# A change to a kernel

A Trainium2 kernel in Tile for eight cores. Each change is traced through the code before it is run; then its result is given, and at the end why.

## The inputs

From the reference program:

~~~python
kernel_name = 'mk_xattn_seq_d2_seqx_r2_97a2a7'
~~~

The reference program's inputs, by name, type and shape, before any split over the cores:

~~~text
x: bfloat16 [8, 512, 640]
ctx_2048: bfloat16 [8, 77, 1024]
fside_S_0: bfloat16 [512]
L0_xattn_Wq: bfloat16 [640, 640]
L0_xattn_Wk: bfloat16 [640, 1024]
L0_xattn_Wv: bfloat16 [640, 1024]
L0_xattn_Wk_ip: bfloat16 [640, 1024]
L0_xattn_Wv_ip: bfloat16 [640, 1024]
L0_xattn_Wo: bfloat16 [640, 640]
L0_xattn_bo: bfloat16 [640]
L1_xattn_W_q: bfloat16 [640, 640]
L1_xattn_W_k: bfloat16 [1024, 640]
L1_xattn_W_v: bfloat16 [1024, 640]
L1_xattn_W_k_ip: bfloat16 [1024, 640]
L1_xattn_W_v_ip: bfloat16 [1024, 640]
L1_xattn_W_out: bfloat16 [640, 640]
L1_xattn_b_out: bfloat16 [640]
~~~

## The kernel

This version passes the check below.

~~~python
from contextlib import ExitStack
import numpy as np
import ml_dtypes
from concourse import bass, mybir
from concourse.libnrt import PhysicalAddress, get_dma_mask_from_physical, logical_to_physical_core_id
C8 = ("core_a", "core_b", "hbm")
BF = mybir.dt.bfloat16
F32 = mybir.dt.float32
ACT = mybir.ActivationFunctionType
ALU = mybir.AluOpType
AX = mybir.AxisListType
T0, T1, NIP = 77, 73, 4
SCALE = 1.0 / float(np.sqrt(32.0))
def input_shard_spec():
    return {"x": (C8, None, None), "ctx_2048": (C8, None, None)}
class Order:
    HOP = 70.0
    def __init__(self, slots, events):
        self.free = {k: [0.0] * n for k, n in slots.items()}
        self.eng = {"D": 0.0, "A": 0.0, "P": 0.0}
        self.ev = dict(events)
        self.pe = 0.0
        self.streams = []
    def add(self, prio, gen):
        st = {"prio": prio, "gen": gen, "ready": self.pe, "n": len(self.streams)}
        self.streams.append(st)
        st["req"] = next(gen, None)
    def start_of(self, st):
        r = st["req"]
        if any(e not in self.ev for e in r.get("needs", ())):
            return None
        t = max([self.pe, st["ready"]] + [self.ev[e] for e in r.get("needs", ())])
        for tag, n in r.get("acq", {}).items():
            f = sorted(self.free[tag])
            if len(f) < n:
                return None
            t = max(t, f[n - 1])
        return t
    def run(self):
        while True:
            live = [s_ for s_ in self.streams if s_["req"] is not None]
            if not live:
                return
            cand = [(self.start_of(s_), s_) for s_ in live]
            cand = [(t, s_) for t, s_ in cand if t is not None]
            assert cand, "no stream can go on"
            first = min(t for t, _ in cand)
            t, st = min(((t, s_) for t, s_ in cand if t <= first + 60.0), key=lambda c: (c[1]["prio"], c[0], c[1]["n"]))
            r = st["req"]
            for tag, n in r.get("acq", {}).items():
                self.free[tag].sort()
                del self.free[tag][:n]
            end = t + r["pe"] * 1.13
            if r["pe"] > 0:
                self.pe = end
            picks = []
            done = end
            for e, dur in r.get("post", ()):
                if e == "E":
                    e = min("DA", key=lambda q: max(self.eng[q], done))
                picks.append(e)
                done = max(done + self.HOP, self.eng[e]) + dur
                self.eng[e] = done
            par = done
            for e, dur in r.get("par", ()):
                if e == "E":
                    e = min("DA", key=lambda q: max(self.eng[q], end))
                picks.append(e)
                fin = max(end + self.HOP, self.eng[e]) + dur
                self.eng[e] = fin
                par = max(par, fin)
            done = par + self.HOP if picks else end
            for tag, n in r.get("rel", {}).items():
                self.free[tag] += [done] * n
            if "sets" in r:
                self.ev[r["sets"]] = done
            st["ready"] = done if r.get("sync") else end
            try:
                st["req"] = st["gen"].send(picks)
            except StopIteration:
                st["req"] = None
def rq(pe, **kw):
    return dict(pe=float(pe), **kw)
def dve(n):
    return 65 + n / 0.96
def act(n):
    return 55 + n / 1.2
def kernel(tc, ins, outs):
    nc = tc.nc
    out = outs[0]
    x, ctx = ins["x"], ins["ctx_2048"]
    pid = nc.partition_id()
    bf = ml_dtypes.bfloat16
    ident_np = np.eye(128, dtype=np.float32).astype(bf)
    sel_np = np.zeros((128, 5, 80), np.float32)
    for j in range(4):
        for i in range(5):
            sel_np[32 * j + i, i, :] = -1.0
    dmask_np = np.zeros((128, 4), np.float32)
    for n in range(4):
        dmask_np[73 + n, n] = 1.0
    ident_d = nc.inline_tensor(ident_np, name="c_ident")
    sel_d = nc.inline_tensor(sel_np.astype(bf).reshape(128, 400), name="c_sel")
    dmask_d = nc.inline_tensor(dmask_np, name="c_dmask")
    with (
        tc.sbuf_pool(name="w", bufs=1) as wp,
        tc.sbuf_pool(name="act", bufs=1) as ap,
        tc.psum_pool(name="ps", bufs=1) as pp,
    ):
        rr = [0]
        def evac(o, i, eng=None):
            if eng is None:
                eng = rr[0] % 2
                rr[0] += 1
            if eng in (0, "D"):
                nc.vector.tensor_copy(out=o, in_=i)
            else:
                nc.scalar.copy(out=o, in_=i)
        def ps_st(shape, dt, name):
            return pp.tile(shape, dt, name=name, tag="st", bufs=4)
        def ps_g(shape, dt, name):
            return pp.tile(shape, dt, name=name, tag="g", bufs=4)
        dma = nc.sync.dma_start
        ident = wp.tile([128, 128], BF, name="ident")
        dma(out=ident[:], in_=ident_d[:, :])
        x_n = wp.tile([128, 4, 640], BF, name="x_n")
        for h in range(2):
            dma(
                out=x_n[:, 2 * h : 2 * h + 2, :],
                in_=x[0, 256 * h : 256 * (h + 1), :].rearrange("(t p) c -> p t c", p=128),
            )
        misc = wp.tile([9, 128], BF, name="misc")
        nc.gpsimd.dma_start(out=misc[0:5, :], in_=ins["L0_xattn_bo"].rearrange("(m p) -> m p", p=128))
        nc.gpsimd.dma_start(out=misc[5:9, :], in_=ins["fside_S_0"].rearrange("(m p) -> m p", p=128))
        sel = wp.tile([128, 5, 80], BF, name="sel")
        nc.gpsimd.dma_start(out=sel[:].rearrange("p a b -> p (a b)"), in_=sel_d[:, :])
        dmask = wp.tile([128, 4], F32, name="dmask")
        nc.gpsimd.dma_start(out=dmask[:], in_=dmask_d[:, :])
        def load_l0(name, cols):
            ts = []
            for r in range(5):
                t = wp.tile([128, cols], BF, name=f"n_{name}{r}", tag="wst", bufs=12)
                dma(out=t[:], in_=ins[name][128 * r : 128 * (r + 1), :])
                ts.append(t)
            return ts
        wq_n = load_l0("L0_xattn_Wq", 640)
        ctx_n = wp.tile([T0, 1024], BF, name="ctx_n")
        dma(out=ctx_n[:], in_=ctx[0])
        wk_n = load_l0("L0_xattn_Wk", 1024)
        wv_n = load_l0("L0_xattn_Wv", 1024)
        wo_n = load_l0("L0_xattn_Wo", 640)
        def load_l1(name, ch, pieces):
            t = wp.tile([128, ch, 640], BF, name=f"w_{name}", tag={"L1_xattn_W_k_ip": "big2", "L1_xattn_W_v_ip": "big3"}.get(name, name))
            v = ins[name].rearrange("(k p) c -> p k c", p=128)
            st = ch // pieces
            for a in range(pieces):
                e = ch if a == pieces - 1 else (a + 1) * st
                dma(out=t[:, a * st : e, :], in_=v[:, a * st : e, :])
            return t
        wk1 = load_l1("L1_xattn_W_k", 8, 2)
        wq1 = load_l1("L1_xattn_W_q", 5, 1)
        wv1 = load_l1("L1_xattn_W_v", 8, 2)
        wkip = load_l1("L1_xattn_W_k_ip", 8, 2)
        wvip = load_l1("L1_xattn_W_v_ip", 8, 2)
        wout = load_l1("L1_xattn_W_out", 5, 1)
        VO = wp.tile([81, 640], BF, name="VO")
        dma(out=VO[80:81, :], in_=ins["L1_xattn_b_out"][:].unsqueeze(0))
        nc.scalar.preload_act_table_set("natural_log_exp_and_others")
        KBD0 = wp.tile([128, 5, 4, T0], BF, name="KBD0")
        nc.gpsimd.memset(KBD0[:], 0.0)
        mnat = [wp.tile([128, 2, 4, 32], BF, name=f"mnat{h}") for h in range(2)]
        for h in range(2):
            nc.gpsimd.memset(mnat[h][:], 0.0)
        V0 = wp.tile([T0, 20, 33], BF, name="V0")
        nc.gpsimd.memset(V0[:, :, 32:33], 1.0)
        KBD1 = wp.tile([128, 5, 4, T1], BF, name="KBD1")
        nc.gpsimd.memset(KBD1[:], 0.0)
        KIPBD = wp.tile([128, 5, 4, NIP], BF, name="KIPBD")
        nc.gpsimd.memset(KIPBD[:], 0.0)
        VBT = wp.tile([128, 5, 20, NIP], BF, name="VBT")
        nc.gpsimd.memset(VBT[:], 0.0)
        V1 = wp.tile([T1, 20, 37], BF, name="V1")
        nc.gpsimd.memset(V1[:, :, 32:33], 1.0)
        ones = wp.tile([128, 80], F32, name="ones")
        nc.gpsimd.memset(ones[:], 1.0)
        ones_b = wp.tile([128, 1], BF, name="ones_b")
        nc.gpsimd.memset(ones_b[:], 1.0)
        pips = [ap.tile([128, 81], BF, name=f"pip{t}") for t in range(4)]
        for t in range(4):
            nc.gpsimd.memset(pips[t][:, 80:81], 1.0)
        warm = wp.tile([128, 512], BF, name="warm")
        nc.vector.memset(warm[:], 0.0)
        ctxT = wp.tile([128, 8, 80], BF, name="ctxT")
        miscT = wp.tile([128, 9], F32, name="miscT")
        xT = wp.tile([128, 5, 512], BF, name="xT")
        x1T = wp.tile([128, 5, 512], BF, name="x1T")
        G1, S1 = {"g": 1}, {"st": 1}
        def tr_ctx():
            e_ = yield rq(450, acq=G1, rel=G1, post=[("E", dve(616))], needs=["ctx"], sets="ctxT")
            p = ps_g([128, 8, 80], BF, "p_ctx")
            for e in range(8):
                nc.tensor.transpose(out=p[:, e, :T0], in_=ctx_n[:, 128 * e : 128 * (e + 1)], identity=ident[:T0, :T0])
            evac(ctxT[:, :, :T0], p[:, :, :T0], e_[0])
            e_ = yield rq(60, acq=G1, rel=G1, post=[("E", 80)], sets="misc")
            pm = ps_g([128, 16], BF, "p_misc")
            nc.tensor.transpose(out=pm[:, :9], in_=misc[:], identity=ident[:9, :9])
            evac(miscT[:], pm[:, :9], e_[0])
        def tr_x(h):
            for t in (2 * h, 2 * h + 1):
                e_ = yield rq(320, acq=S1, rel=S1, post=[("E", dve(640))], needs=[f"x{h}"], sets=f"xT{t}")
                p = ps_st([128, 5, 128], BF, "p_x")
                for c in range(5):
                    nc.tensor.transpose(out=p[:, c, :], in_=x_n[:, t, 128 * c : 128 * (c + 1)], identity=ident[:])
                evac(xT[:, :, 128 * t : 128 * (t + 1)], p[:], e_[0])
        def wtrans(ns, ch, wt, name, tag="st", eng="E"):
            for r in range(5):
                e_ = yield rq(
                    60 * ch,
                    acq={tag: 1},
                    rel={tag: 1},
                    post=[(eng, dve(128 * ch))],
                    needs=[f"{name}{r}"],
                    sets=f"{name}T{r}",
                )
                p = (ps_st if tag == "st" else ps_g)([128, ch, 128], BF, "p_" + name)
                for c in range(ch):
                    nc.tensor.transpose(out=p[:, c, :], in_=ns[r][:, 128 * c : 128 * (c + 1)], identity=ident[:])
                evac(wt[:, :, 128 * r : 128 * (r + 1)], p[:], e_[0])
        def qproj(w, src, h, qT, needs, name, wname=None):
            for m0 in (0, 2, 4):
                n = min(2, 5 - m0)
                for mi in range(n):
                    m = m0 + mi
                    last = mi == n - 1
                    e_ = yield rq(
                        580,
                        acq=G1 if mi == 0 else {},
                        rel=G1 if last else {},
                        post=[("A", act(256 * n))] if last else [],
                        needs=needs + ([f"{wname}{m}"] if wname else []),
                        **({"sets": name} if last and m0 == 4 else {}),
                    )
                    if mi == 0:
                        p = ps_g([128, 2, 256], F32, "p_q")
                    for k in range(5):
                        nc.tensor.matmul(
                            out=p[:, mi, :],
                            lhsT=w[:, k, 128 * m : 128 * (m + 1)],
                            rhs=src[:, k, 256 * h : 256 * (h + 1)],
                            start=k == 0,
                            stop=k == 4,
                        )
                evac(qT[:, m0 : m0 + n, :], p[:, :n, :], 1)
        def rsqrt(o, i):
            nc.scalar.activation(out=o, in_=i, func=ACT.Ln)
            nc.scalar.activation(out=o, in_=o, func=ACT.Exp, scale=-0.5)
        def kproj(w, tok, kT, needs, name, KBD=None, wname=None, bd=None):
            t0, t1 = tok
            T = t1 - t0
            for i in range(5):
                last = i == 4
                e_ = yield rq(
                    8 * max(28, T * 0.45),
                    acq=G1 if i == 0 else {},
                    rel=G1 if last else {},
                    post=([("E", dve(5 * T))] if last else []),
                    par=([(e, dve(5 * T)) for e in "DADA"] if last and KBD is not None else []),
                    needs=needs + ([f"{wname}{i}"] if wname else []),
                    **({"sets": name} if last else {}),
                )
                if i == 0:
                    p = ps_g([128, 5, T], F32, "p_k")
                for e in range(8):
                    nc.tensor.matmul(
                        out=p[:, i, :],
                        lhsT=w[:, e, 128 * i : 128 * (i + 1)],
                        rhs=ctxT[:, e, t0:t1],
                        start=e == 0,
                        stop=e == 7,
                    )
            if KBD is not None:
                for j in range(4):
                    evac(KBD[32 * j : 32 * (j + 1), :, j, :], p[32 * j : 32 * (j + 1)], j % 2)
            evac(kT[:], p[:], e_[0])
            if bd is not None:
                yield rq(0, needs=[name], post=[("P", 4 * (66 + 13 * T) if bd is not VBT else 1800)], sets=name + "bd")
                for j in range(4):
                    if bd is VBT:
                        for i in range(5):
                            nc.gpsimd.tensor_copy(
                                out=VBT[32 * j : 32 * (j + 1), i, 4 * i + j, :], in_=kT[32 * j : 32 * (j + 1), i, :]
                            )
                    else:
                        nc.gpsimd.tensor_copy(out=bd[32 * j : 32 * (j + 1), :, j, :], in_=kT[32 * j : 32 * (j + 1), :, :])
        def vnat(vT, T, V, need, name):
            yield rq(320, acq=G1, rel=G1, post=[("A", act(640))], needs=[need], sets=name)
            p = ps_g([128, 5, 128], BF, "p_v")
            for i in range(5):
                nc.tensor.transpose(out=p[:T, i, :], in_=vT[:, i, :], identity=ident[:])
            evac(V[:, :, 0:32], p[:T].rearrange("t i (j d) -> t (i j) d", d=32), 1)
        def maxes(qT, KBD, T, h, needs, mT, name):
            m = mnat[h]
            for t in range(2):
                for i in range(5):
                    yield rq(
                        4 * T * 0.45,
                        acq=G1,
                        rel=G1,
                        post=[("D", dve(4 * T))],
                        needs=needs,
                        sync=(t == 1 and i == 4),
                    )
                    p = ps_g([128, 4, T], F32, "p_nat")
                    nc.tensor.matmul(
                        out=p[:],
                        lhsT=qT[:, i, 128 * t : 128 * (t + 1)],
                        rhs=KBD[:, i, :, :],
                        start=True,
                        stop=True,
                    )
                    nc.vector.tensor_reduce(out=m[:, t, :, i], in_=p[:], axis=AX.X, op=ALU.max)
            yield rq(130, acq=G1, rel=G1, post=[("A", act(256))], sets=name)
            p = ps_g([128, 2, 128], BF, "p_mT")
            for t in range(2):
                nc.tensor.transpose(out=p[:, t, :], in_=m[:, t].rearrange("p j k -> p (j k)"), identity=ident[:])
            evac(mT[:], p[:].rearrange("p t s -> p (t s)"), 1)
        def probs(qT, kT, mT, T, pt, need, name):
            for i0 in (0, 2, 4):
                n = min(2, 5 - i0)
                yield rq(
                    250 * n,
                    acq={"st": 4},
                    rel={"st": 4},
                    post=[("A", act(256 * n))] * 4,
                    needs=[need],
                    **({"sets": name} if i0 == 4 else {}),
                )
                sts = [ps_st([128, 2, 256], F32, "p_st") for _ in range(4)]
                for ii in range(n):
                    for j in range(4):
                        nc.tensor.matmul(
                            out=sts[j][:T, ii, :],
                            lhsT=kT[32 * j : 32 * (j + 1), i0 + ii, :T],
                            rhs=qT[32 * j : 32 * (j + 1), i0 + ii, :],
                            start=True,
                            stop=False,
                            tile_position=(32 * j, 0),
                        )
                    for j in range(4):
                        nc.tensor.matmul(
                            out=sts[j][:T, ii, :],
                            lhsT=sel[32 * j : 32 * (j + 1), i0 + ii, :T],
                            rhs=mT[32 * j : 32 * (j + 1), :],
                            start=False,
                            stop=True,
                            tile_position=(32 * j, 0),
                        )
                for j in range(4):
                    nc.scalar.activation(
                        out=pt[:T, i0 : i0 + n, j, :], in_=sts[j][:T, :n, :], func=ACT.Exp, scale=SCALE
                    )
        def pvs_of(pt, V, W, T, t, at, pvs, needs):
            for b in range(2):
                post = [("D", 127.0), ("D", dve(320))]
                if pvs is not None:
                    post.append(("A", act(50)))
                yield rq(10 * 33, acq=G1, rel=G1, post=post, needs=needs)
                pv = ps_g([128, 10, W], F32, "p_pv")
                for q in range(10):
                    hd = 10 * b + q
                    i, j = divmod(hd, 4)
                    nc.tensor.matmul(
                        out=pv[:, q, :],
                        lhsT=pt[:T, i, j, 128 * t : 128 * (t + 1)],
                        rhs=V[:, hd, :],
                        start=True,
                        stop=True,
                    )
                rs = ap.tile([128, 10], F32, name="rs", tag="rs", bufs=4)
                nc.vector.reciprocal(out=rs[:], in_=pv[:, :, 32])
                nc.vector.tensor_tensor(
                    out=at[:, b], in0=pv[:, :, 0:32], in1=rs[:].unsqueeze(2).broadcast_to([128, 10, 32]), op=ALU.mult
                )
                if pvs is not None:
                    nc.scalar.copy(out=pvs[:, 10 * b : 10 * (b + 1), :], in_=pv[:, :, 32:37])
        def attnT(at, t, aT, name, needs=()):
            e_ = yield rq(320, acq=G1, rel=G1, post=[("E", dve(640))], sets=name, needs=list(needs))
            p = ps_g([128, 5, 128], BF, "p_aT")
            af = at[:].rearrange("p b q d -> p (b q d)")
            for c in range(5):
                nc.tensor.transpose(out=p[:, c, :], in_=af[:, 128 * c : 128 * (c + 1)], identity=ident[:])
            evac(aT[:, :, 128 * t : 128 * (t + 1)], p[:], e_[0])
        def at_tile():
            return ap.tile([128, 2, 10, 32], BF, name="attn", tag="attn", bufs=4)
        def attn0(pt, t, h, aT):
            at = at_tile()
            yield from pvs_of(pt, V0, 33, T0, t, at, None, [f"pt0{h}", "V0"])
            yield rq(0, post=[("D", 1)], sync=True)
            yield from attnT(at, t, aT, f"aT0{h}{t}")
        def outproj0(aT, h, woT, on_act):
            for m in range(5):
                yield rq(
                    700 if on_act else 580,
                    acq=G1,
                    rel=G1,
                    post=[("A", 150 + 213)] if on_act else [("D", dve(256))],
                    needs=[f"aT0{h}0", f"aT0{h}1", f"woT{m}", "misc"],
                    **({"sets": f"x1T{h}"} if m == 4 else {}),
                )
                p = ps_g([128, 256], F32, "p_o")
                for k in range(5):
                    nc.tensor.matmul(
                        out=p[:],
                        lhsT=woT[:, k, 128 * m : 128 * (m + 1)],
                        rhs=aT[:, k, :],
                        start=k == 0,
                        stop=k == 4 and not on_act,
                    )
                o = x1T[:, m, 256 * h : 256 * (h + 1)]
                res = xT[:, m, 256 * h : 256 * (h + 1)]
                if on_act:
                    nc.tensor.matmul(out=p[:], lhsT=ident[:], rhs=res, start=False, stop=True)
                    nc.scalar.activation(out=o, in_=p[:], func=ACT.Identity, bias=miscT[:, m : m + 1])
                else:
                    nc.vector.scalar_tensor_tensor(
                        out=o, in0=p[:], scalar=miscT[:, m : m + 1], in1=res, op0=ALU.add, op1=ALU.add
                    )
        G = wp.tile([T0, T0], F32, name="G")
        Gb = wp.tile([T1, T1], BF, name="Gb")
        def gram():
            yield rq(280, acq=G1, rel=G1, post=[("D", dve(80)), ("D", 90)], needs=["ctxT"], sets="gd")
            pg = ps_g([128, 80], F32, "p_G")
            for e in range(8):
                nc.tensor.matmul(out=pg[:T0, :T0], lhsT=ctxT[:, e, :T0], rhs=ctxT[:, e, :T0], start=e == 0, stop=e == 7)
            evac(G[:], pg[:T0, :T0], 0)
            nc.gpsimd.tensor_copy(out=Gb[:], in_=G[:T1, :T1])
            gd = wp.tile([T0, NIP], F32, name="gd")
            nc.vector.tensor_tensor(out=gd[:], in0=G[:, T1:T0], in1=dmask[:T0, :], op=ALU.mult)
            yield rq(
                40, acq=G1, rel=G1, post=[("D", 80), ("A", 70), ("A", 70), ("D", 80), ("P", 300)], needs=["gd"], sets="gip"
            )
            pr = ps_g([128, NIP], F32, "p_r")
            nc.tensor.matmul(out=pr[:T0, :], lhsT=ones[:T0, :T0], rhs=gd[:], start=True, stop=True)
            rn = wp.tile([T0, NIP], F32, name="rn")
            nc.vector.tensor_scalar(out=rn[:], in0=pr[:T0, :], scalar1=1e-24, scalar2=None, op0=ALU.max)
            rn2 = wp.tile([T0, NIP], F32, name="rn2")
            rsqrt(rn2[:], rn[:])
            gip = wp.tile([T1, NIP], BF, name="gip")
            nc.vector.tensor_tensor(out=gip[:], in0=G[:T1, T1:T0], in1=rn2[:T1, :], op=ALU.mult)
            nc.gpsimd.tensor_copy(out=V1[:, :, 33:37], in_=gip[:].unsqueeze(1).broadcast_to([T1, 20, NIP]))
        def vo_prod():
            for c0, c1 in ((0, 384), (384, 640)):
                yield rq(
                    5 * (c1 - c0) * 0.45,
                    acq=G1,
                    rel=G1,
                    post=[("A", act(c1 - c0))],
                    needs=["vipTbd", "Lout"],
                    sets="VO",
                )
                pvo = ps_g([128, 512], F32, "p_vo")
                for k in range(5):
                    nc.tensor.matmul(
                        out=pvo[:80, : c1 - c0],
                        lhsT=VBT[:, k].rearrange("p a n -> p (a n)"),
                        rhs=wout[:, k, c0:c1],
                        start=k == 0,
                        stop=k == 4,
                    )
                evac(VO[:80, c0:c1], pvo[:80, : c1 - c0], 1)
        o_sb = [wp.tile([128, 640], BF, name=f"o{t}") for t in range(4)]
        def gprod(pt, tt, pgp, on_pool):
            h, t = divmod(tt, 2)
            for i in range(5):
                pool = i in on_pool
                yield rq(
                    235,
                    acq=S1,
                    rel=S1,
                    post=([("A", act(512))] + ([("D", dve(256))] if tt > 1 else [])) if pool else [("D", dve(512))],
                    needs=[f"pt1{h}", "gd"],
                    **({"sets": f"pgp{tt}"} if i == 4 else {}),
                )
                p = ps_st([128, 4, 128], F32, "p_gp")
                src = pt[:T1, i, :, 128 * t : 128 * (t + 1)]
                nc.tensor.matmul(out=p[:T1], lhsT=Gb[:], rhs=src, start=True, stop=True)
                if pool:
                    mul = nc.gpsimd.tensor_tensor if tt < 2 else nc.vector.tensor_tensor
                    gs = ap.tile([T1, 4, 128], BF, name="gs", tag="gs", bufs=2)
                    nc.scalar.copy(out=gs[:], in_=p[:T1])
                    mul(out=pgp[:, i], in0=gs[:], in1=src, op=ALU.mult)
                else:
                    nc.vector.tensor_tensor(out=pgp[:, i], in0=p[:T1], in1=src, op=ALU.mult)
        def small(shape, name):
            return ap.tile(shape, F32, name=name, tag=name, bufs=2)
        def ipweights(qT, pgp, pvs, tt):
            h, t = divmod(tt, 2)
            yield rq(
                750,
                acq=G1,
                rel=G1,
                needs=[f"pgp{tt}", "kipTbd"],
                post=[("D", 200), ("A", 80), ("A", 80), ("D", 150), ("D", 150)],
            )
            sm = ps_g([128, 100], F32, "p_sm")
            for i in range(5):
                nc.tensor.matmul(
                    out=sm[:, 16 * i : 16 * (i + 1)],
                    lhsT=qT[:, i, 128 * t : 128 * (t + 1)],
                    rhs=KIPBD[:, i].rearrange("p j n -> p (j n)"),
                    start=True,
                    stop=True,
                )
            for hd in range(20):
                i, j = divmod(hd, 4)
                nc.tensor.matmul(
                    out=sm[:, 80 + hd : 81 + hd], lhsT=pgp[:, i, j, :], rhs=ones_b[:T1, :], start=True, stop=True
                )
            z = small([128, 20], "z")
            nc.vector.scalar_tensor_tensor(
                out=z[:], in0=pvs[:, :, 0], scalar=1e-24, in1=pvs[:, :, 0], op0=ALU.mult, op1=ALU.mult
            )
            z2 = small([128, 20], "z2")
            nc.vector.tensor_tensor(out=z2[:], in0=sm[:, 80:100], in1=z[:], op=ALU.max)
            r = small([128, 20], "r")
            rsqrt(r[:], z2[:])
            f = small([128, 20, NIP], "f")
            nc.vector.tensor_tensor(
                out=f[:], in0=pvs[:, :, 1:5], in1=r[:].unsqueeze(2).broadcast_to([128, 20, NIP]), op=ALU.mult
            )
            f2 = small([128, 20, NIP], "f2")
            nc.vector.scalar_tensor_tensor(
                out=f2[:].rearrange("p a n -> p (a n)"),
                in0=sm[:, 0:80],
                scalar=2.0 * SCALE,
                in1=f[:].rearrange("p a n -> p (a n)"),
                op0=ALU.mult,
                op1=ALU.add,
            )
            yield rq(
                0,
                post=[("D", 150), ("D", 150), ("A", 120), ("D", 150), ("D", 220), ("D", 150)],
                sets=f"pip{tt}",
            )
            mx = small([128, 20], "mx")
            nc.vector.tensor_reduce(out=mx[:], in_=f2[:], axis=AX.X, op=ALU.max)
            f3 = small([128, 20, NIP], "f3")
            nc.vector.tensor_tensor(
                out=f3[:], in0=f2[:], in1=mx[:].unsqueeze(2).broadcast_to([128, 20, NIP]), op=ALU.subtract
            )
            e = small([128, 20, NIP], "e")
            nc.scalar.activation(out=e[:], in_=f3[:], func=ACT.Exp, scale=0.5)
            s = small([128, 20], "s")
            nc.vector.tensor_reduce(out=s[:], in_=e[:], axis=AX.X, op=ALU.add)
            ri = small([128, 20], "ri")
            nc.vector.reciprocal(out=ri[:], in_=s[:])
            nc.vector.scalar_tensor_tensor(
                out=pips[tt][:, 0:80].rearrange("p (a n) -> p a n", n=NIP),
                in0=e[:],
                scalar=miscT[:, 5 + tt : 6 + tt],
                in1=ri[:].unsqueeze(2).broadcast_to([128, 20, NIP]),
                op0=ALU.mult,
                op1=ALU.mult,
            )
        def out_main(tt, aT, po):
            h, t = divmod(tt, 2)
            for c0, c1 in ((0, 384), (384, 640)):
                yield rq(6 * (c1 - c0) * 0.45, acq=G1, needs=[f"aT1{tt}", "Lout"])
                p = ps_g([128, 512], F32, "p_out")
                po.append(p)
                for k in range(5):
                    nc.tensor.matmul(
                        out=p[:, : c1 - c0],
                        lhsT=aT[:, k, 128 * t : 128 * (t + 1)],
                        rhs=wout[:, k, c0:c1],
                        start=k == 0,
                        stop=False,
                    )
                for m in range(c0 // 128, c1 // 128):
                    o = 128 * m - c0
                    nc.tensor.matmul(
                        out=p[:, o : o + 128],
                        lhsT=x1T[:, m, 128 * tt : 128 * (tt + 1)],
                        rhs=ident[:],
                        start=False,
                        stop=False,
                    )
        def out_ip(tt, po):
            yield rq(60, acq=S1, rel=S1, needs=[f"pip{tt}"], post=[("A", act(128))], sync=True)
            pp_ = ps_st([128, 128], BF, "p_pip")
            nc.tensor.transpose(out=pp_[:81, :], in_=pips[tt][:], identity=ident[:])
            pipT = ap.tile([81, 128], BF, name="pipT", tag="pipT", bufs=2)
            evac(pipT[:], pp_[:81], 1)
            yield rq(300, rel={"g": 2}, needs=["VO"], par=[("A", act(384)), ("D", dve(256))], sets=f"o{tt}")
            ot = o_sb[tt]
            for b, (c0, c1) in enumerate(((0, 384), (384, 640))):
                nc.tensor.matmul(out=po[b][:, : c1 - c0], lhsT=pipT[:], rhs=VO[:, c0:c1], start=False, stop=True)
                evac(ot[:, c0:c1], po[b][:, : c1 - c0], 1 - b)
            if tt < 3:
                gather(tt, tt, 0, 640)
            else:
                gather(3, 3, 0, 384)
                gather(4, 3, 384, 640)
        link = ExitStack()
        every, cc_box = [], []
        def open_link():
            every.extend(wp.tile([128, 8, 640], BF, name=f"every{t}", tag=f"big{t}") for t in range(4))
            cc_box.append(
                link.enter_context(
                    tc.collective(
                        replica_groups=[list(range(8))], shared_outs=[e_[:] for e_ in every], sems=5
                    )
                )
            )
        def gather(sem, t, c0, c1):
            cc = cc_box[0]
            ev = every[t]
            for arm in tc.SwitchCoreId([mybir.EngineType.Pool], n=512):
                lg = arm.logical
                r_ = lg % 8
                phys = [logical_to_physical_core_id(lg - r_ + q, arm.node_id_4, trn_type="TRN2") for q in range(8)]
                pa = PhysicalAddress.from_phys(phys[0])
                masks = [get_dma_mask_from_physical(p_, phys[0]) for p_ in phys]
                if r_ == 0:
                    if sem == 0:
                        cc.wait_entry_barrier(synchronizes=[e_[:] for e_ in every])
                    cc.wait_inc(
                        cc.sems[sem], sum(bin(m).count("1") for m in masks[1:]), acquire=[ev[:, :, c0:c1]]
                    )
                else:
                    cc.remote_dma(
                        ev[:, r_, c0:c1],
                        o_sb[t][:, c0:c1],
                        remote_sem=cc.sems[sem],
                        pid=pa.pnc,
                        routing_id=pa.rid,
                        dma_engine_mask=masks[r_],
                    )
            rows = slice(128 * t, 128 * (t + 1))
            nc.sync.dma_start(cond=(pid == 0), cond_hint=True, out=out[0, rows, c0:c1], in_=o_sb[t][:, c0:c1])
            nc.sync.dma_start(
                cond=(pid == 0),
                cond_hint=True,
                out=out[1:8, rows, c0:c1].rearrange("b p c -> p b c"),
                in_=ev[:, 1:8, c0:c1],
            )
        def half(name, L, shape):
            return [ap.tile(shape, BF, name=f"{name}{L}{h}", tag=f"{name}{h}") for h in range(2)]
        wqT = wp.tile([128, 5, 640], BF, name="wqT")
        wkT = wp.tile([128, 8, 640], BF, name="wkT", tag="big0")
        wvT = wp.tile([128, 8, 640], BF, name="wvT", tag="big1")
        woT = wp.tile([128, 5, 640], BF, name="woT")
        kT0 = wp.tile([128, 5, T0], BF, name="kT0")
        vT0 = wp.tile([128, 5, T0], BF, name="vT0")
        kT1 = wp.tile([128, 5, T1], BF, name="kT1")
        vT1 = wp.tile([128, 5, T1], BF, name="vT1")
        kipT = wp.tile([128, 5, NIP], BF, name="kipT")
        vipT = wp.tile([128, 5, NIP], BF, name="vipT")
        ev = {}
        clock = 2200.0
        for name, kb in (
            [("x0", 328), ("x1", 328)]
            + [(f"wq{r}", 164) for r in range(5)]
            + [("ctx", 158)]
            + [(f"wk{r}", 262) for r in range(5)]
            + [(f"wv{r}", 262) for r in range(5)]
            + [(f"wo{r}", 164) for r in range(5)]
            + [("Lk", 1311), ("Lq", 819), ("Lv", 1311), ("Lkip", 1311), ("Lvip", 1311), ("Lout", 819)]
        ):
            clock += kb / 0.33
            ev[name] = clock + 400
        order = Order({"g": 4, "st": 4}, ev)
        def half_stream(h):
            q0, mT0 = q0s[h], mT0s[h]
            yield from tr_x(h)
            yield from qproj(wqT, xT, h, q0, [f"xT{2 * h}", f"xT{2 * h + 1}"], f"q0{h}", "wqT")
            yield from maxes(q0, KBD0, T0, h, ["kT0", f"q0{h}"], mT0, f"mT0{h}")
            yield from probs(q0, kT0, mT0, T0, pt0s[h], f"mT0{h}", f"pt0{h}")
            order.add(prio[h], attn0(pt0s[h], 0, h, aT0s[h]))
            yield from attn0(pt0s[h], 1, h, aT0s[h])
            yield from outproj0(aT0s[h], h, woT, h == 1)
            q1 = ap.tile([128, 5, 256], BF, name=f"qT1{h}", tag=f"qT{h}")
            yield from qproj(wq1, x1T, h, q1, [f"x1T{h}", "Lq"], f"q1{h}")
            mT1 = ap.tile([128, 256], BF, name=f"mT1{h}", tag=f"mT{h}")
            yield from maxes(q1, KBD1, T1, h, ["kT1bd", f"q1{h}"], mT1, f"mT1{h}")
            pt1 = ap.tile([128, 5, 4, 256], BF, name=f"pt1{h}", tag=f"pt{h}")
            yield from probs(q1, kT1, mT1, T1, pt1, f"mT1{h}", f"pt1{h}")
            aT1 = ap.tile([128, 5, 256], BF, name=f"aT1{h}", tag=f"aT{h}")
            for t in range(2):
                order.add(3.2 + 0.1 * (2 * h + t), tile_stream(h, t, q1, pt1, aT1))
        def tile_stream(h, t, q1, pt1, aT1):
            tt = 2 * h + t
            pgp = ap.tile([T1, 5, 4, 128], BF, name="pgp", tag="pgp", bufs=2)
            pvs = ap.tile([128, 20, 5], F32, name="pvs", tag="pvs", bufs=2)
            at = at_tile()
            yield from gprod(pt1, tt, pgp, (1, 3))
            if tt == 0:
                open_link()
            yield from pvs_of(pt1, V1, 37, T1, t, at, pvs, ["V1", "gip"])
            yield from ipweights(q1, pgp, pvs, tt)
            yield from attnT(at, t, aT1, f"aT1{tt}")
            po = []
            yield from out_main(tt, aT1, po)
            yield from out_ip(tt, po)
        prio = [1.0, 1.2]
        q0s = half("qT", 0, [128, 5, 256])
        mT0s = half("mT", 0, [128, 256])
        pt0s = half("pt", 0, [128, 5, 4, 256])
        aT0s = half("aT", 0, [128, 5, 256])
        def heat():
            yield rq(2600, acq=G1, rel=G1)
            p = ps_g([128, 512], F32, "p_warm")
            for _ in range(7):
                nc.tensor.matmul(out=p[:], lhsT=warm[:, 0:128], rhs=warm[:], start=True, stop=True)
        def feed0():
            yield from wtrans(wq_n, 5, wqT, "wq")
            yield from tr_ctx()
            yield from wtrans(wk_n, 8, wkT, "wk")
            yield from kproj(wkT, (0, T0), kT0, ["ctxT"], "kT0", KBD=KBD0, wname="wkT")
        def feed1():
            yield from wtrans(wv_n, 8, wvT, "wv", eng="A")
            yield from kproj(wvT, (0, T0), vT0, ["ctxT"], "vT0", wname="wvT")
            yield from vnat(vT0, T0, V0, "vT0", "V0")
            yield from wtrans(wo_n, 5, woT, "wo", tag="g")
            yield from kproj(wk1, (0, T1), kT1, ["ctxT", "Lk"], "kT1", bd=KBD1)
        def feed2():
            yield from gram()
            yield from kproj(wv1, (0, T1), vT1, ["ctxT", "Lv"], "vT1")
            yield from vnat(vT1, T1, V1, "vT1", "V1")
            yield from kproj(wkip, (T1, T0), kipT, ["ctxT", "Lkip"], "kipT", bd=KIPBD)
            yield from kproj(wvip, (T1, T0), vipT, ["ctxT", "Lvip"], "vipT", bd=VBT)
            yield from vo_prod()
        with tc.manual_schedule(engines={mybir.EngineType.PE, mybir.EngineType.Pool}):
            order.add(0.0, heat())
            order.add(0.5, feed0())
            order.add(1.5, feed1())
            order.add(1.6, feed2())
            for h in range(2):
                order.add(prio[h], half_stream(h))
            order.run()
            link.close()
~~~

## The check

Each version is built for the chip and then run in the instruction-level simulator with its race detector on. The run must end, and the outputs must be finite and agree with the reference within bounds. A version can fail by a data race, a semaphore race, a deadlock, NaN or inf, wrong values, a read of memory that it has not written, or a refusal by the build. The simulator fills memory that was never written with NaN and refuses most reads of bytes that still belong to an earlier tile. Tile gives a tile its slot at its first write; tiles of one tag take their slots in the order in which the code first writes them, while other ready work may be reordered; a deadlock over slots is found when the kernel is built.

## Change 1, to the kernel above

~~~diff
--- before.py
+++ after.py
@@ -139,7 +139,7 @@
         def load_l0(name, cols):
             ts = []
             for r in range(5):
-                t = wp.tile([128, cols], BF, name=f"n_{name}{r}", tag="wst", bufs=12)
+                t = wp.tile([128, cols], BF, name=f"n_{name}{r}", tag="wst", bufs=10)
                 dma(out=t[:], in_=ins[name][128 * r : 128 * (r + 1), :])
                 ts.append(t)
             return ts
@@ -168,8 +168,8 @@
         nc.scalar.preload_act_table_set("natural_log_exp_and_others")
         KBD0 = wp.tile([128, 5, 4, T0], BF, name="KBD0")
         nc.gpsimd.memset(KBD0[:], 0.0)
-        mnat = [wp.tile([128, 2, 4, 32], BF, name=f"mnat{h}") for h in range(2)]
-        for h in range(2):
+        mnat = [wp.tile([128, 4, 32], BF, name=f"mnat{h}") for h in range(4)]
+        for h in range(4):
             nc.gpsimd.memset(mnat[h][:], 0.0)
         V0 = wp.tile([T0, 20, 33], BF, name="V0")
         nc.gpsimd.memset(V0[:, :, 32:33], 1.0)
@@ -298,73 +298,12 @@
             for i in range(5):
                 nc.tensor.transpose(out=p[:T, i, :], in_=vT[:, i, :], identity=ident[:])
             evac(V[:, :, 0:32], p[:T].rearrange("t i (j d) -> t (i j) d", d=32), 1)
-        def maxes(qT, KBD, T, h, needs, mT, name):
-            m = mnat[h]
-            for t in range(2):
-                for i in range(5):
-                    yield rq(
-                        4 * T * 0.45,
-                        acq=G1,
-                        rel=G1,
-                        post=[("D", dve(4 * T))],
-                        needs=needs,
-                        sync=(t == 1 and i == 4),
-                    )
-                    p = ps_g([128, 4, T], F32, "p_nat")
-                    nc.tensor.matmul(
-                        out=p[:],
-                        lhsT=qT[:, i, 128 * t : 128 * (t + 1)],
-                        rhs=KBD[:, i, :, :],
-                        start=True,
-                        stop=True,
-                    )
-                    nc.vector.tensor_reduce(out=m[:, t, :, i], in_=p[:], axis=AX.X, op=ALU.max)
-            yield rq(130, acq=G1, rel=G1, post=[("A", act(256))], sets=name)
-            p = ps_g([128, 2, 128], BF, "p_mT")
-            for t in range(2):
-                nc.tensor.transpose(out=p[:, t, :], in_=m[:, t].rearrange("p j k -> p (j k)"), identity=ident[:])
-            evac(mT[:], p[:].rearrange("p t s -> p (t s)"), 1)
-        def probs(qT, kT, mT, T, pt, need, name):
-            for i0 in (0, 2, 4):
-                n = min(2, 5 - i0)
-                yield rq(
-                    250 * n,
-                    acq={"st": 4},
-                    rel={"st": 4},
-                    post=[("A", act(256 * n))] * 4,
-                    needs=[need],
-                    **({"sets": name} if i0 == 4 else {}),
-                )
-                sts = [ps_st([128, 2, 256], F32, "p_st") for _ in range(4)]
-                for ii in range(n):
-                    for j in range(4):
-                        nc.tensor.matmul(
-                            out=sts[j][:T, ii, :],
-                            lhsT=kT[32 * j : 32 * (j + 1), i0 + ii, :T],
-                            rhs=qT[32 * j : 32 * (j + 1), i0 + ii, :],
-                            start=True,
-                            stop=False,
-                            tile_position=(32 * j, 0),
-                        )
-                    for j in range(4):
-                        nc.tensor.matmul(
-                            out=sts[j][:T, ii, :],
-                            lhsT=sel[32 * j : 32 * (j + 1), i0 + ii, :T],
-                            rhs=mT[32 * j : 32 * (j + 1), :],
-                            start=False,
-                            stop=True,
-                            tile_position=(32 * j, 0),
-                        )
-                for j in range(4):
-                    nc.scalar.activation(
-                        out=pt[:T, i0 : i0 + n, j, :], in_=sts[j][:T, :n, :], func=ACT.Exp, scale=SCALE
-                    )
         def pvs_of(pt, V, W, T, t, at, pvs, needs):
             for b in range(2):
                 post = [("D", 127.0), ("D", dve(320))]
                 if pvs is not None:
                     post.append(("A", act(50)))
-                yield rq(10 * 33, acq=G1, rel=G1, post=post, needs=needs)
+                yield rq(10 * 30, acq=G1, rel=G1, post=post, needs=needs)
                 pv = ps_g([128, 10, W], F32, "p_pv")
                 for q in range(10):
                     hd = 10 * b + q
@@ -391,10 +330,17 @@
                 nc.tensor.transpose(out=p[:, c, :], in_=af[:, 128 * c : 128 * (c + 1)], identity=ident[:])
             evac(aT[:, :, 128 * t : 128 * (t + 1)], p[:], e_[0])
         def at_tile():
-            return ap.tile([128, 2, 10, 32], BF, name="attn", tag="attn", bufs=4)
-        def attn0(pt, t, h, aT):
+            return ap.tile([128, 2, 10, 32], BF, name="attn", tag="attn", bufs=3)
+        def attn0(tt, q0, aT):
+            h, t = divmod(tt, 2)
+            def q(i):
+                return q0[:, i, 128 * t : 128 * (t + 1)]
+            mT = ap.tile([128, 128], BF, name="mT", tag="mT", bufs=4)
+            yield from tile_max(0, tt, q, KBD0, T0, mT, ["kT0", f"q0{h}"])
+            pt = ap.tile([T0, 5, 4, 128], BF, name="pt", tag="pt", bufs=4)
+            yield from tile_probs(0, tt, q, kT0, T0, mT, pt)
             at = at_tile()
-            yield from pvs_of(pt, V0, 33, T0, t, at, None, [f"pt0{h}", "V0"])
+            yield from pvs_of(pt, V0, 33, T0, 0, at, None, [f"pt0{tt}", "V0"])
             yield rq(0, post=[("D", 1)], sync=True)
             yield from attnT(at, t, aT, f"aT0{h}{t}")
         def outproj0(aT, h, woT, on_act):
@@ -469,28 +415,93 @@
                     )
                 evac(VO[:80, c0:c1], pvo[:80, : c1 - c0], 1)
         o_sb = [wp.tile([128, 640], BF, name=f"o{t}") for t in range(4)]
-        def gprod(pt, tt, pgp, on_pool):
-            h, t = divmod(tt, 2)
+        def gprod(pt, tt, pgp, on_act):
             for i in range(5):
-                pool = i in on_pool
+                via = i in on_act
                 yield rq(
                     235,
-                    acq=S1,
-                    rel=S1,
-                    post=([("A", act(512))] + ([("D", dve(256))] if tt > 1 else [])) if pool else [("D", dve(512))],
-                    needs=[f"pt1{h}", "gd"],
+                    acq={'st': 1},
+                    rel={'st': 1},
+                    post=([("A", act(512)), ("D", dve(256))] if via else [("D", dve(512))]),
+                    needs=[f"pt1{tt}", "gd"],
                     **({"sets": f"pgp{tt}"} if i == 4 else {}),
                 )
-                p = ps_st([128, 4, 128], F32, "p_gp")
-                src = pt[:T1, i, :, 128 * t : 128 * (t + 1)]
+                p = (ps_st if 'st' == "st" else ps_g)([128, 4, 128], F32, "p_gp")
+                src = pt[:T1, i]
                 nc.tensor.matmul(out=p[:T1], lhsT=Gb[:], rhs=src, start=True, stop=True)
-                if pool:
-                    mul = nc.gpsimd.tensor_tensor if tt < 2 else nc.vector.tensor_tensor
+                if via:
                     gs = ap.tile([T1, 4, 128], BF, name="gs", tag="gs", bufs=2)
                     nc.scalar.copy(out=gs[:], in_=p[:T1])
-                    mul(out=pgp[:, i], in0=gs[:], in1=src, op=ALU.mult)
+                    nc.vector.tensor_tensor(out=pgp[:, i], in0=gs[:], in1=src, op=ALU.mult)
                 else:
                     nc.vector.tensor_tensor(out=pgp[:, i], in0=p[:T1], in1=src, op=ALU.mult)
+        def tile_q(tt, q):
+            for m0, m1 in ((0, 4), (4, 5)):
+                for m in range(m0, m1):
+                    last = m == m1 - 1
+                    yield rq(
+                        290,
+                        acq=G1 if m == m0 else {},
+                        rel=G1 if last else {},
+                        post=[("A", act(128 * (m1 - m0)))] if last else [],
+                        needs=[f"x1T{tt // 2}", "Lq"],
+                        **({"sets": f"q1{tt}"} if m == 4 else {}),
+                    )
+                    if m == m0:
+                        p = ps_g([128, 4, 128], F32, "p_q")
+                    for k in range(5):
+                        nc.tensor.matmul(
+                            out=p[:, m - m0, :],
+                            lhsT=wq1[:, k, 128 * m : 128 * (m + 1)],
+                            rhs=x1T[:, k, 128 * tt : 128 * (tt + 1)],
+                            start=k == 0,
+                            stop=k == 4,
+                        )
+                evac(q[:, m0:m1, :], p[:, : m1 - m0, :], 1)
+        def tile_max(L, tt, q, KBD, T, mT, needs):
+            m = mnat[tt]
+            for i in range(5):
+                yield rq(4 * T * 0.45, acq=G1, rel=G1, post=[("D", dve(4 * T))], needs=needs, sync=i == 4)
+                p = ps_g([128, 4, T], F32, "p_nat")
+                nc.tensor.matmul(out=p[:], lhsT=q(i), rhs=KBD[:, i, :, :], start=True, stop=True)
+                nc.vector.tensor_reduce(out=m[:, :, i], in_=p[:], axis=AX.X, op=ALU.max)
+            yield rq(70, acq=G1, rel=G1, post=[("A", act(128))], sets=f"mT{L}{tt}")
+            p = ps_g([128, 128], BF, "p_mT")
+            nc.tensor.transpose(out=p[:], in_=m[:].rearrange("p j k -> p (j k)"), identity=ident[:])
+            evac(mT[:], p[:], 1)
+        def tile_probs(L, tt, q, kT, T, mT, pt):
+            for i0, i1 in ((0, 3), (3, 5)):
+                n = i1 - i0
+                yield rq(
+                    130 * n,
+                    acq={"st": 4},
+                    rel={"st": 4},
+                    post=[("A", act(128 * n))] * 4,
+                    needs=[f"mT{L}{tt}"],
+                    **({"sets": f"pt{L}{tt}"} if i1 == 5 else {}),
+                )
+                sts = [ps_st([128, 3, 128], F32, "p_st") for _ in range(4)]
+                for i in range(i0, i1):
+                    for j in range(4):
+                        nc.tensor.matmul(
+                            out=sts[j][:T, i - i0, :],
+                            lhsT=kT[32 * j : 32 * (j + 1), i, :T],
+                            rhs=q(i)[32 * j : 32 * (j + 1)],
+                            start=True,
+                            stop=False,
+                            tile_position=(32 * j, 0),
+                        )
+                    for j in range(4):
+                        nc.tensor.matmul(
+                            out=sts[j][:T, i - i0, :],
+                            lhsT=sel[32 * j : 32 * (j + 1), i, :T],
+                            rhs=mT[32 * j : 32 * (j + 1), :],
+                            start=False,
+                            stop=True,
+                            tile_position=(32 * j, 0),
+                        )
+                for j in range(4):
+                    nc.scalar.activation(out=pt[:T, i0:i1, j, :], in_=sts[j][:T, :n, :], func=ACT.Exp, scale=SCALE)
         def small(shape, name):
             return ap.tile(shape, F32, name=name, tag=name, bufs=2)
         def ipweights(qT, pgp, pvs, tt):
@@ -506,7 +517,7 @@
             for i in range(5):
                 nc.tensor.matmul(
                     out=sm[:, 16 * i : 16 * (i + 1)],
-                    lhsT=qT[:, i, 128 * t : 128 * (t + 1)],
+                    lhsT=qT[:, i, :],
                     rhs=KIPBD[:, i].rearrange("p j n -> p (j n)"),
                     start=True,
                     stop=True,
@@ -571,7 +582,7 @@
                 for k in range(5):
                     nc.tensor.matmul(
                         out=p[:, : c1 - c0],
-                        lhsT=aT[:, k, 128 * t : 128 * (t + 1)],
+                        lhsT=aT[:, k, :],
                         rhs=wout[:, k, c0:c1],
                         start=k == 0,
                         stop=False,
@@ -671,41 +682,40 @@
             ev[name] = clock + 400
         order = Order({"g": 4, "st": 4}, ev)
         def half_stream(h):
-            q0, mT0 = q0s[h], mT0s[h]
+            q0 = q0s[h]
             yield from tr_x(h)
             yield from qproj(wqT, xT, h, q0, [f"xT{2 * h}", f"xT{2 * h + 1}"], f"q0{h}", "wqT")
-            yield from maxes(q0, KBD0, T0, h, ["kT0", f"q0{h}"], mT0, f"mT0{h}")
-            yield from probs(q0, kT0, mT0, T0, pt0s[h], f"mT0{h}", f"pt0{h}")
-            order.add(prio[h], attn0(pt0s[h], 0, h, aT0s[h]))
-            yield from attn0(pt0s[h], 1, h, aT0s[h])
+            for t in range(2):
+                order.add(prio[h] + 0.05 * t, attn0(2 * h + t, q0, aT0s[h]))
             yield from outproj0(aT0s[h], h, woT, h == 1)
-            q1 = ap.tile([128, 5, 256], BF, name=f"qT1{h}", tag=f"qT{h}")
-            yield from qproj(wq1, x1T, h, q1, [f"x1T{h}", "Lq"], f"q1{h}")
-            mT1 = ap.tile([128, 256], BF, name=f"mT1{h}", tag=f"mT{h}")
-            yield from maxes(q1, KBD1, T1, h, ["kT1bd", f"q1{h}"], mT1, f"mT1{h}")
-            pt1 = ap.tile([128, 5, 4, 256], BF, name=f"pt1{h}", tag=f"pt{h}")
-            yield from probs(q1, kT1, mT1, T1, pt1, f"mT1{h}", f"pt1{h}")
-            aT1 = ap.tile([128, 5, 256], BF, name=f"aT1{h}", tag=f"aT{h}")
             for t in range(2):
-                order.add(3.2 + 0.1 * (2 * h + t), tile_stream(h, t, q1, pt1, aT1))
-        def tile_stream(h, t, q1, pt1, aT1):
-            tt = 2 * h + t
+                order.add(prio1[2 * h + t], tile_stream(2 * h + t))
+        def tile_stream(tt):
+            q1 = ap.tile([128, 5, 128], BF, name="qL", tag="qL", bufs=3)
+            yield from tile_q(tt, q1)
+            mT1 = ap.tile([128, 128], BF, name="mT", tag="mT", bufs=4)
+            yield from tile_max(1, tt, lambda i: q1[:, i, :], KBD1, T1, mT1, ["kT1bd", f"q1{tt}"])
+            pt1 = ap.tile([T0, 5, 4, 128], BF, name="pt", tag="pt", bufs=4)
+            yield from tile_probs(1, tt, lambda i: q1[:, i, :], kT1, T1, mT1, pt1)
             pgp = ap.tile([T1, 5, 4, 128], BF, name="pgp", tag="pgp", bufs=2)
             pvs = ap.tile([128, 20, 5], F32, name="pvs", tag="pvs", bufs=2)
+            order.add(prio1[tt] + 0.02, gate_stream(tt, q1, pt1, pgp, pvs))
             at = at_tile()
+            yield from pvs_of(pt1, V1, 37, T1, 0, at, pvs, [f"pt1{tt}", "V1", "gip"])
+            yield rq(0, post=[("D", 1)], sync=True)
+            aT1 = ap.tile([128, 5, 128], BF, name="aL", tag="aL", bufs=2)
+            yield from attnT(at, 0, aT1, f"aT1{tt}")
+            po = []
+            yield from out_main(tt, aT1, po)
+            yield from out_ip(tt, po)
+        def gate_stream(tt, q1, pt1, pgp, pvs):
             yield from gprod(pt1, tt, pgp, (1, 3))
             if tt == 0:
                 open_link()
-            yield from pvs_of(pt1, V1, 37, T1, t, at, pvs, ["V1", "gip"])
             yield from ipweights(q1, pgp, pvs, tt)
-            yield from attnT(at, t, aT1, f"aT1{tt}")
-            po = []
-            yield from out_main(tt, aT1, po)
-            yield from out_ip(tt, po)
         prio = [1.0, 1.2]
+        prio1 = [1.05, 1.15, 1.3, 1.4]
         q0s = half("qT", 0, [128, 5, 256])
-        mT0s = half("mT", 0, [128, 256])
-        pt0s = half("pt", 0, [128, 5, 4, 256])
         aT0s = half("aT", 0, [128, 5, 256])
         def heat():
             yield rq(2600, acq=G1, rel=G1)
~~~

### Trace

1. Diff in order.
- `load_l0`: tag `wst` goes from 12 slots to 10.
- `mnat`: two [128,2,4,32] tiles become four [128,4,32].
- `maxes` and `probs` are removed; `tile_max`, `tile_probs` and `tile_q` replace them per 128-row tile, on tags `g` and `st`.
- `pvs_of`: only a model cost changes.
- `at_tile`: tag `attn` goes from 4 to 3.
- `attn0` now does max, probs, PV and transpose per tile. New tags: `mT` x4 and `pt` x4.
- `gprod`: the Pool multiply moves to VectorE.
- `ipweights` and `out_main` drop their slices of `qT` and `aT`.
- `half_stream`, `tile_stream` and the new `gate_stream` bring tags `qL` x3 and `aL` x2, and priorities 1.05 to 1.42 instead of 3.2 and up.

2. SBUF, bytes per partition. Changes: `wst` -4096, `attn` -1280, `qL` +3840, `aL` +2560. `pt` stays 20480 (4 x 5120), `mT` stays 1024, `mnat` stays 1024. The net is +1024. The total for pool `w`, with 20480 for `wst`, six L1 weights at 53760, `big0`/`big1` at 20480 and the rest, is 150340. Pool `act` is 160+3840+2048+10240+800+3520+512+5120+5120+1024+20480+3840+2560 = 59264. The sum is 209604. The Trainium skill puts usable space at about 208 KiB = 212992. Rounding tiles to 32 bytes adds about 1 KiB, so it fits with some 2 KiB over.

3. PSUM. `p_nat` is 4·77·4 = 1232 B, `p_st` [128,3,128] is 1536, `p_q` [128,4,128] is 2048. Each is within a bank; 4 + 4 slots fill 8 banks. In `tile_q` the groups m=0..3 share a bank, but each runs k=0..4 before the next `start`. The skill says a first matmul clears bits, not data, and a finished group is not added to again, so the clears do no harm. In `tile_probs` each row tile j writes its own `sts[j]`, so no two row tiles meet in one bank.

4. Shapes. `m[:, :, i]` is [128,4], matching a reduction of [128,4,T]. Columns 5..31 of `mnat` keep the memset zero, and `sel` has zero rows there. The transpose gives rows 32j+k, and `mT[32j:32j+32, :]` is [32,128] against `q(i)[32j:...]` [32,128]. `pt[:T, i0:i1, j, :]` is [T,n,128]. `src = pt[:T1, i]` is [73,4,128], matching `pgp[:, i]`. `pvs_of(..., 0, ...)` reads columns 0:128. `attnT(at, 0, aT1, ...)` fills all of `aL`. All are legal, and GpSimd gains no PSUM operand.

5. `wst` with 10. `wq0..4` and `wk0..4` take the ten; `wv0..4` take the `wq` slots and `wo0..4` the `wk` slots. The `wq` and `wk` transposes depend on neither later load, and `wo` transposes follow `kproj(wvT...)`. No cycle appears.

6. `mT` and `pt`, 4 slots for 8 tiles. L1 tile tt begins only after `outproj0` of its half, which needs `aT0{h}0` and `aT0{h}1`, so L0's PV for that half is already on the PE queue. At most one `pt` per tt is live, four in all.

7. `attn`, 3 slots. Could four tiles be between PV and transpose? Suppose V0 arrives with all four waiting. PV of tile 0 takes the PE to 678 and VectorE to 1599; `attnT` may start at 1670. By then tiles 1 and the first block of 2 are issued (PE at 1695), and `attnT` of tile 0 outranks the rest. Tile 3 is written fourth, after it. Three suffice on this timing.

8. Does `ipweights` read `pvs` before `pvs_of` is traced? It names only `pgp{tt}` and `kipTbd`. `kipTbd` comes from `feed2` after `gip` and `V1`, and `pgp{tt}` follows `pt1{tt}`. So whenever `ipweights` may start, `pvs_of` may start no later, needs the same one `g` slot, and has priority `prio1[tt]` against `prio1[tt] + 0.02`. Both blocks are picked first, so the read is covered.

9. `qL`, `pgp`, `pvs` against PE order. The fourth `qL` waits for `ipweights` of an earlier tile, and the third `pgp`/`pvs` for `ipweights(0)`. PE is in written order, so `tile_max` of tile 3 written before `ipweights(0)` would hang. `kipTbd` needs `Lkip`, modelled at 2200 + 9826/0.33 + 400 = 32.4 µs, and `feed2` has priority 1.6. The L0 work plus K projection adds to about 38 µs of PE cost, times 1.13 about 43, and L1 of half 0 outranks half 1. So tiles 2 and 3 start well past 40 µs, and waits on VectorE and ScalarE leave PE gaps for `feed2`. This is likely in order, but rests on the model's times, not on a line that forces it.

10. `g` held by `out_main`. Two tiles hold all four slots until `out_ip`, which needs `pip` and `VO`; `vo_prod` needs a `g` slot and ranks lower. Both need `Lout` at 38.8 µs. `out_main(1)` comes after tile 1's PV, max, probs and transpose, later than `vipT` (36.3 µs plus about 3). `vo_prod` should be placed first; if not, the assertion "no stream can go on" fires. This too is open on paper.

11. `open_link` after `gprod(0)`: `every2` and `every3` take the slots of `wkip` and `wvip`, whose PE readers may be written later. If the Pool-side entry waits on those slots ahead of the `KIPBD` copies, with `ipweights(0)` ahead of the `wvip` projection, a cycle would form. This is open on paper.

12. `aL` with 2: `attnT(2)`'s copy waits for `out_main(0)`, while PE goes on past it, since the blocked copy holds just one `g` slot. `out_main(0)` outranks `out_main(2)`. `gather(0)` follows `pip0`, hence after `open_link`.

13. Weighing. Space, shapes, banks and the `pvs` read close by lines. What stays open is slot deadlock from streams reordered by priority, with the riskiest being `ipweights(0)` against third `pgp` and fourth `qL`; `x1T{h}` gating tiles 2 and 3 delays them past `kipTbd`. The forecast is a pass, with deadlock the main alternative.

Verdict before the run: it passes the check (chance of passing: 61 in 100).

### Result

The version deadlocked.

~~~text
concourse.bass_interp.DeadlockException: Deadlock detected!
Tile qL_1385 (needed by I-1454, InstTensorCopy from kernel.py::118) is waiting for a slot of tag 'qL' (without tag= or offset=, a tile's tag is its name) of pool 'act' (bufs=3); all of that tag's slots are held by qL_1290, qL_1291, qL_1384.
If the tiles on a line above must be live at the same time, raise bufs= for their tag or give some of them another tag.
Core 0, ins I-1619, InstMatmult from kernel.py::466 deadlocked waiting for instruction I-1454, InstTensorCopy from kernel.py::118 to complete in instruction I-1619
Core 0, ins I-1620, InstTensorReduce from kernel.py::467 deadlocked waiting for instruction I-1619, InstMatmult from kernel.py::466 to complete in instruction I-1620
Core 0, ins I-1622, InstMatmult from kernel.py::466 deadlocked waiting for instruction I-1454, InstTensorCopy from kernel.py::118 to complete in instruction I-1622
Core 0, ins I-1622, InstMatmult from kernel.py::466 deadlocked waiting for instruction I-1619, InstMatmult from kernel.py::466 to start in instruction I-1622
Core 0, ins I-1623, InstTensorReduce from kernel.py::467 deadlocked waiting for instruction I-1622, InstMatmult from kernel.py::466 to complete in instruction I-1623
Core 0, ins I-1625, InstMatmult from kernel.py::466 deadlocked waiting for instruction I-1622, InstMatmult from kernel.py::466 to start in instruction I-1625
Core 0, ins I-1626, InstTensorReduce from kernel.py::467 deadlocked waiting for i
~~~

## Trying a fix

Step 9 found it: `qL_1385`, waited on by copy I-1454, is the fourth `qL`; `qL_1290`, `qL_1291` and `qL_1384` hold all three slots, and `tile_max` matmul I-1619 blocks TensorE, likely before `ipweights(0)`. A fourth slot is needed; `pgp`, `pvs` and `open_link` share the early-order slip.

~~~diff
--- before.py
+++ after.py
@@ -403,5 +403,5 @@
                     post=[("A", act(c1 - c0))],
                     needs=["vipTbd", "Lout"],
-                    sets="VO",
+                    **({"sets": "VO"} if c1 == 640 else {}),
                 )
                 pvo = ps_g([128, 512], F32, "p_vo")
@@ -424,5 +424,5 @@
                     rel={'st': 1},
                     post=([("A", act(512)), ("D", dve(256))] if via else [("D", dve(512))]),
-                    needs=[f"pt1{tt}", "gd"],
+                    needs=[f"pt1{tt}", "gd"] + ([f"gw{tt - 2}"] if tt > 1 else []),
                     **({"sets": f"pgp{tt}"} if i == 4 else {}),
                 )
@@ -511,5 +511,6 @@
                 acq=G1,
                 rel=G1,
-                needs=[f"pgp{tt}", "kipTbd"],
+                needs=[f"pgp{tt}", "kipTbd", f"aT1{tt}"],
+                sets=f"gw{tt}",
                 post=[("D", 200), ("A", 80), ("A", 80), ("D", 150), ("D", 150)],
             )
@@ -577,5 +578,5 @@
             h, t = divmod(tt, 2)
             for c0, c1 in ((0, 384), (384, 640)):
-                yield rq(6 * (c1 - c0) * 0.45, acq=G1, needs=[f"aT1{tt}", "Lout"])
+                yield rq(6 * (c1 - c0) * 0.45, acq=G1, needs=[f"gw{tt}", "Lout", "VO"])
                 p = ps_g([128, 512], F32, "p_out")
                 po.append(p)
@@ -692,5 +693,5 @@
                 order.add(prio1[2 * h + t], tile_stream(2 * h + t))
         def tile_stream(tt):
-            q1 = ap.tile([128, 5, 128], BF, name="qL", tag="qL", bufs=3)
+            q1 = ap.tile([128, 5, 128], BF, name="qL", tag="qL", bufs=4)
             yield from tile_q(tt, q1)
             mT1 = ap.tile([128, 128], BF, name="mT", tag="mT", bufs=4)
@@ -702,5 +703,6 @@
             order.add(prio1[tt] + 0.02, gate_stream(tt, q1, pt1, pgp, pvs))
             at = at_tile()
-            yield from pvs_of(pt1, V1, 37, T1, 0, at, pvs, [f"pt1{tt}", "V1", "gip"])
+            after = [f"gw{tt - 2}"] if tt > 1 else []
+            yield from pvs_of(pt1, V1, 37, T1, 0, at, pvs, [f"pt1{tt}", "V1", "gip"] + after)
             yield rq(0, post=[("D", 1)], sync=True)
             aT1 = ap.tile([128, 5, 128], BF, name="aL", tag="aL", bufs=2)
@@ -711,6 +713,4 @@
         def gate_stream(tt, q1, pt1, pgp, pvs):
             yield from gprod(pt1, tt, pgp, (1, 3))
-            if tt == 0:
-                open_link()
             yield from ipweights(q1, pgp, pvs, tt)
         prio = [1.0, 1.2]
@@ -741,4 +741,5 @@
             yield from kproj(wvip, (T1, T0), vipT, ["ctxT", "Lvip"], "vipT", bd=VBT)
             yield from vo_prod()
+            open_link()
         with tc.manual_schedule(engines={mybir.EngineType.PE, mybir.EngineType.Pool}):
             order.add(0.0, heat())
~~~

Four `qL` slots hold all four tiles. The `gw` events place each third and fourth `pgp` and `pvs` after the reads that free a slot; `open_link` now follows both late projections, and `out_main` now needs `VO`, so it cannot starve them. SBUF grows by 1280 bytes to about 211712 of about 212,800. Left are that margin, the order of the gathers and `aL` with two slots; a pass is likelier than not. Chance of passing: 77 in 100.

The patched version passed the check.

The run confirms that the patched version passes the check; it was not run on a chip. With `bufs=4` each of the four `q1` tiles has its own slot, so the reported wait cannot arise. The other hunks add order that the reported fault does not call for; none was tested alone, so the run does not show whether the kernel would pass without them. That `pgp`, `pvs` and `open_link` "share the early-order slip" is a guess: the printed part of the message names only `qL`. Some overlap of `gate_stream` and `out_main` is given up. Tracking `qL` in `Order` was another place.

## Why change 1 failed

The deciding rule comes from the code and the message: in the fixed TensorE order of `tc.manual_schedule`, the last TensorE reader that frees a slot must be written before any TensorE instruction that depends on the tile of that tag that takes this slot. The last reader of each `q1` is the first matmul group of its `ipweights`. The message does not name it, but the three slots are still held while the fourth tile's `tile_max` matmul I-1619 blocks TensorE, so none of those readers can run. `Order` tracks only `{"g": 4, "st": 4}`. Before the change `q1` came from `qT{h}`, one slot per half, reused after that half's layer-0 reads.

On a chip. The build stops while the instructions are being ordered, so no program exists and nothing reaches a chip.

The trace in hindsight. Step 9 went wrong in its weighing. It named the hang, then closed it with "This is likely in order".

It set a summed PE cost of about 43 µs against the 32.4 µs arrival of `Lkip`. Arrival is not `kipTbd`: `kproj(wkip, ...)` and the Pool copy come later, in `feed2` at priority 1.6, which ranks below every tile. `ipweights(0)` must also come after `tile_max`, `tile_probs` and `gprod` of its tile, whereas the fourth tile's `tile_max` needs only `kT1bd` and its own `q1`. `start_of` checks `needs` and the tags in `acq`, and neither mentions `qL`.

The 209604-byte total in step 2 recounts correctly, but its split does not: the four `pips` tiles, 648 bytes, come from pool `act` and are counted there under `w`.

The patched version keeps `pgp` at `bufs=2` and orders it with `gw` events; it also orders the `g` holding of step 10 and moves the `open_link` of step 11. The printed part of the failing run's message reports none of these three, so the runs do not show that they were faults. Step 13 ranked the right danger, but only as an alternative. Its claim that `x1T{h}` delays tiles 2 and 3 past `kipTbd` rests on the same comparison, and no line forces that order.

To carry over. When a change splits work into more streams than a rotating tag has slots and PE order is fixed by a hand-written scheduler, check that the scheduler itself tracks that tag, or that its events or the order it really writes place a releasing reader before each instruction in that order that depends on a reused slot; otherwise give the tag a slot for every tile. Input arrival times do not establish that order.
